# A change to a kernel

A Trainium2 kernel in raw Bass. Each change is traced through the code before it is run; then its result is given, and at the end why.

## The inputs

From the reference program:

~~~python
kernel_name = 'mk_cond_resid_d2_seqx_r4_64bf8c'
~~~

The reference program's inputs, by name, type and shape:

~~~text
x: float32 [16, 256, 512]
cond_2048: float32 [16, 512]
L0_cond_W_emb: float32 [512, 1024]
L0_cond_b_emb: float32 [1024]
L0_cond_g_norm: float32 [512]
L0_cond_W_qkv: float32 [512, 1536]
L0_cond_g_q: float32 [32]
L0_cond_g_k: float32 [32]
L0_cond_W_out: float32 [512, 512]
L1_cond_W_ih: float32 [512, 1536]
L1_cond_W_hh: float32 [512, 1536]
L1_cond_b_ih: float32 [1536]
L1_cond_b_hh: float32 [1536]
~~~

## The kernel

This version passes the check below. Parts that the changes do not touch are left out, as marked.

~~~python
from contextlib import ExitStack
import concourse.bass as bass
from concourse import mybir
F32 = mybir.dt.float32
F32R = mybir.dt.float32r
BF16 = mybir.dt.bfloat16
ALU = mybir.AluOpType
ACT = mybir.ActivationFunctionType
AXX = mybir.AxisListType.X
NB = 16
T = 256
D = 512
NH = 16
DH = 32
KC = 4
ST = 8
NT = T // ST
NU = NB * 8
EPS = 1e-6
ADDR = 16512
SPACE = 212832
PASS = [("rows", 1, 0), ("rows", 1, 1)]
for _b in range(NB):
# ... lines 24 to 28 left out
    if _n < NB:
        PASS += [("turn", _n, 0, 1), ("project", _n, 0, 0), ("turn", _n, 1, 1), ("project", _n, 1, 0), ("turn", _n, 0, 0),
                 ("project", _n, 0, 2), ("turn", _n, 1, 0), ("project", _n, 1, 2)]
    if _m < NB:
        PASS += [("rows", _m, 0), ("rows", _m, 1)]
    PASS += [("out", _b, 0)]
BANK = {p: (7, 3)[k % 2] for k, p in enumerate(PASS)}
# ... lines 36 to 55 stand in the diff
        base = [ADDR]
        def sb(name, shape, dt=F32):
            n = 2 if dt == BF16 else 4
            for k in shape[1:]:
                n *= k
            h = nc.alloc_sbuf_tensor_at(name, shape, dt, offset=base[0])
            base[0] += (n + 31) // 32 * 32
            assert base[0] <= ADDR + SPACE, name
            return h[:]
        ident = sb("ident", [128, 128])
# ... lines 66 to 81 left out
        bias = sb("bias", [128, 3 * D])
        a_w = base[0]
        wqh = sb("wqh", [128, KC, 3 * D], F32R)
        wql = sb("wql", [128, KC, 3 * D], F32R)
        a_st = base[0]
        st = [(sb(f"kst{e}", [128, 4, 2, KC, 128], F32R), sb(f"qst{e}", [128, 4, 2, KC, 128], F32R)) for e in range(2)]
        a_kh = base[0]
        kh, kl, qh, ql = (sb(n, [128, 2, KC, 128], F32R) for n in ("kh", "kl", "qh", "ql"))
        a_xf = base[0]
        xf = sb("xf", [128, 2, T])
        a_xh = base[0]
        xh = sb("xh", [128, KC, T], F32R)
        xl = sb("xl", [128, KC, T], F32R)
        a_xb = base[0]
        xb = sb("xb", [128, 2, D])
        raw = sb("raw", [128, 2, D])
        a_wo = base[0]
        wo_h = sb("wo_h", [128, KC, D], F32R)
        a_wl = base[0]
        wo_l = sb("wo_l", [128, KC, D], F32R)
        oh = sb("oh", [128, KC, T], F32R)
        ol = sb("ol", [128, KC, T], F32R)
        xres = sb("xres", [128, D])
        x1s = sb("x1s", [128, D])
        V = sb("V", [128, 2, 2, D])
        a_sq = base[0]
        sq = sb("sq", [128, 2, D])
        a_P = base[0]
        P = sb("P", [128, 2, 4, T])
        PT = sb("PT", [128, 4, 2, 128])
        base[0] = a_st
# ... lines 113 to 118 left out
        E = sb("E", [128, NB])
        assert base[0] <= a_kh
        base[0] = a_P
        bhh = sb("bhh", [128, 3 * D])
        base[0] = a_wl
        wout = sb("wout", [128, KC, D])
        base[0] = a_w
        whh = sb("whh", [128, KC, 3 * D])
        wih_h = sb("wih_h", [128, KC, 3 * D], F32R)
        assert base[0] <= a_st
        wst = sb("wst", [128, KC, 3 * D])
        base[0] = a_st
        wih_l = sb("wih_l", [128, KC, 3 * D], F32R)
        x1h, x1l = (sb(n, [128, 2, KC, 128], F32R) for n in ("x1h", "x1l"))
# ... lines 133 to 162 stand in the diff
        base[0] = a_sq
        hG = sb("hG", [128, 2, 128])
        hT = sb("hT", [128, 128])
        x1n1 = sb("x1n1", [128, D])
        x1n = [x1n0, x1n1]
        assert base[0] <= a_P
        ps = ctx.enter_context(nc.psum_tensor("ps", [128, 8, 512], F32))
        pS = [ps[:, k, :].rearrange("p (j t) -> p j t", t=T) for k in range(3)]
        pP = ps[:, 4:6, :].rearrange("p a (j k t) -> p (a j) k t", j=2, k=2)
        pO = [ps[:, 6, 128 * e:128 * e + 128] for e in range(2)]
        pR = [ps[:, 6, 256 + 128 * e:384 + 128 * e] for e in range(2)]
        pM = ps[:, 7, :]
        F = [ps[:, 3, :], ps[:, 4, :], ps[:, 5, :]]
        pss = ps[:, 6, 0:2 * KC * NB].rearrange("p (m b) -> p m b", b=NB)
        whg = whh.rearrange("p c (g n) -> p c g n", g=3)
        def sem(name):
            return ctx.enter_context(nc.semaphore(name))
        s_x, s_xr, s_lc, s_lwe, s_lwo, s_bl = (sem(n) for n in ("x", "xres", "consts", "wemb", "wout", "biases"))
        s_lw = {g: sem(f"wqkv{g}") for g in range(3)}
        s_id, s_cT, s_cTs, s_cp, s_cd, s_ca, s_ss, s_aff, s_ws, s_wsd, s_woh, s_wi, s_bias = (
            sem(n) for n in ("ident", "cond_turned", "cond_kept", "cond_proj", "cond_low", "cond_high", "ss", "aff", "wq_high",
                             "wq_low", "wo_high", "wo_low", "bias_sum"))
        s_ssx, s_rx, s_xs, s_xT, s_xn, s_xh, s_xlo = (
            sem(n) for n in ("x_squares", "x_rsqrt", "x_scaled", "x_turned", "x_affine", "x_high", "x_low"))
        s_qkv, s_sq, s_red, s_rq, s_nrm, s_qT, s_qTs, s_kTs, s_kst, s_qst, s_v = (
            sem(n) for n in ("projected", "squared", "reduced", "rsqrt", "normed", "turned", "q_parts", "k_parts",
                             "k_stacked", "q_stacked", "v_kept"))
        s_S, s_mx, s_ex, s_ri, s_rb, s_P, s_pa, s_pd, s_rT, s_pv, s_rc, s_o, s_oh, s_ol, s_op = (
            sem(n) for n in ("scores", "maxima", "exps", "recips", "recips_wide", "p_turned", "p_low", "p_high", "recips_turned",
                             "pv", "recips_kept", "o", "o_high", "o_low", "out_proj"))
# ... lines 193 to 203 stand in the diff
            sem(n) for n in ("rz", "rn", "pre_n", "n", "parts_h", "h", "h_turned", "og"))
# ... lines 205 to 211 stand in the diff
            x_v = xscr.rearrange("(t s) b d -> t (s b) d", s=ST)
            x_j = xscr.rearrange("(t s) b (j f) -> t j b s f", s=ST, j=4)
            def load_x(b):
# ... lines 215 to 217 left out
            def stack(b, g):
                if b:
                    emptied(sp, ("turn", b, 1, g))
# ... lines 221 to 240 left out
            def x1_there(tt):
                sp.wait_ge(s_xo[tt // (NT // 2)], 16 * NB)
            def load_x1(tt):
                x1_there(tt)
                if tt >= 2:
# ... lines 246 to 280 stand in the diff
            sp.dma_start(vnat[8:12, :], g_norm.rearrange("(c p) -> c p", p=128)).then_inc(s_lc, 16)
            for j in range(4):
                sp.dma_start(vnat[12:13, 32 * j:32 * j + 32], g_q.rearrange("(o p) -> o p", o=1)).then_inc(s_lc, 16)
# ... lines 284 to 289 left out
            sp.dma_start(bias, b_ih.rearrange("(o n) -> o n", o=1).to_broadcast([128, 3 * D])).then_inc(s_bl, 16)
            sp.dma_start(bhh, b_hh.rearrange("(o n) -> o n", o=1).to_broadcast([128, 3 * D])).then_inc(s_bl, 16)
# ... lines 292 to 294 left out
            for b in range(NB):
# ... lines 296 to 306 left out
                if n < NB:
                    stack(n, 1)
                    stack(n, 0)
# ... lines 310 to 319 stand in the diff
                    load_x1(1)
                    load_gx(0)
                    load_x1(2)
# ... lines 323 to 325 left out
                if m == NB:
                    sp.wait_ge(s_kst, 256 * NB)
                    sp.wait_ge(s_qst, 256 * NB)
                    sp.wait_ge(s_qkv, 6 * NB)
# ... lines 330 to 336 stand in the diff
                        sp.dma_start(hG[32 * j:32 * j + 16, 1, :], cond[:, 128 * j:128 * j + 128]).then_inc(s_b0, 16)
                    for j in range(4):
                        w = W_hh[128 * j:128 * j + 128, :].rearrange("(c f) n -> f c n", c=KC)
                        sp.dma_start(whh[32 * j:32 * j + 32, :, 0:D], w[:, :, 2 * D:3 * D]).then_inc(s_lwh, 16)
                        sp.dma_start(whh[32 * j:32 * j + 32, :, D:3 * D], w[:, :, 0:2 * D]).then_inc(s_lwh, 16)
            o_v = out.rearrange("b (t s) (j f) -> t j b s f", s=ST, j=4)
            stored = 0
            for t in range(T):
                tt, s = t // ST, t % ST
# ... lines 346 to 355 stand in the diff
                            if pt < 2 or t > ST * (pt - 1) - 1:
                                load_g(pt)
                if s == ST - 1:
                    sp.wait_ge(s_og, t + 1)
                    for j in range(4):
                        sp.dma_start(o_v[tt, j], outG[32 * j:32 * j + 16, tt % 2, :, :]).then_inc(s_out[tt % 2], 16)
                    if tt + 2 <= stored:
# ... lines 363 to 369 stand in the diff
            def bank_free(piece):
                if EMPTIED[piece] > 1:
                    pe.wait_ge(s_ev[BANK[piece]], EMPTIED[piece] - 1)
# ... lines 373 to 376 left out
            def x_transpose(b, half, bank):
                v = ps[:, bank, :].rearrange("p (c t) -> p c t", c=2)
                pe.wait_ge(s_xs, 2 * b + 2)
                for k in range(2):
                    for i in range(2):
                        c = 2 * half + k
                        last = pe.transpose(v[:, k, 128 * i:128 * i + 128], xb[:, i, 128 * c:128 * c + 128], ident)
                last.then_inc(s_xT, 1)
            def project(b, i, g, bank):
                pB = ps[:, bank, :]
                m = slice(128 * i, 128 * i + 128)
                n = slice(g * D, (g + 1) * D)
# ... lines 389 to 391 left out
                for c in range(KC):
                    for k, (xp, wp) in enumerate(((xh, wqh), (xl, wqh), (xh, wql))):
                        last = pe.matmul(pB, xp[:, c, m], wp[:, c, n], start=(c == 0 and k == 0), stop=(c == KC - 1 and k == 2))
                last.then_inc(s_qkv, 1)
            def turn(b, i, g, bank):
                r = i
                v = ps[:, bank, :].rearrange("p (c t) -> p c t", c=KC)
                pe.wait_ge(s_nrm, nth(b, i, g) + 1)
                for c in range(KC):
                    last = pe.transpose(v[:, c, :], raw[:, r, 128 * c:128 * c + 128], ident)
                last.then_inc(s_qT, 1)
            def scores(U, h):
                b, c, i = U // 8, U % 4, U % 8 // 4
                H = 2 * U + h
# ... lines 406 to 415 left out
                for j in range(2):
                    last = pe.matmul(pS[H % 3][:, j, :], qst[:, 2 * h + j, i, c, :], kst[:, 2 * h + j, :, c, :],
                                     start=True, stop=True)
                last.then_inc(s_S, 1)
            def turn_p(U):
                for j in range(4):
# ... lines 422 to 425 left out
                    for k in range(2):
                        last = pe.transpose(pP[:, j, k, :], P[:, U % 2, j, 128 * k:128 * k + 128], ident)
                    if j % 2:
                        last.then_inc(s_P, 1)
            def times_v(U):
                b, c = U // 8, U % 4
                e2 = U % 2
# ... lines 433 to 442 left out
                for k in range(2):
                    for j in range(4):
                        h = 4 * c + j
                        last = pe.matmul(pO[e2][32 * j:32 * j + 32, :], V[:, b % 2, k, 32 * h:32 * h + 32], PT[:, j, k, :],
                                         start=(k == 0), stop=(k == 1))
                last.then_inc(s_pv, 1)
# ... lines 449 to 451 left out
                pe.transpose(pR[e2], rB, ident).then_inc(s_rT, 1)
            def out_proj(b, i):
                bank = BANK["out", b, i]
                m = slice(128 * i, 128 * i + 128)
# ... lines 456 to 458 left out
                for c in range(KC):
                    for k, (op, wp) in enumerate(((oh, wo_h), (ol, wo_h), (oh, wo_l))):
                        last = pe.matmul(ps[:, bank, :], op[:, c, m], wp[:, c, :], start=(c == 0 and k == 0),
                                         stop=(c == KC - 1 and k == 2))
                last.then_inc(s_op, 1)
            def turn_x1(tt, bank):
                v = bank.rearrange("p (c t) -> p c t", c=KC)
                pe.wait_ge(s_xl[tt % 2], 16 * (tt // 2 + 1))
                if tt:
                    pe.wait_ge(s_1c, 2 * tt)
                for c in range(KC):
                    last = pe.transpose(v[:, c, :], x1n[tt % 2][:, 128 * c:128 * c + 128], ident)
                last.then_inc(s_1T, 1)
            pe.wait_ge(s_lc, 176)
            pe.wait_ge(s_id, 2)
            for c in range(KC):
                pe.transpose(pM[:, NB * c:NB * c + NB], cnat[:, 128 * c:128 * c + 128], ident[0:NB, 0:NB])
            pe.transpose(pM[:, 128:142], vnat, ident[0:14, 0:14]).then_inc(s_cT, 1)
            pe.wait_ge(s_cTs, 2)
            pe.wait_ge(s_lwe, 16)
            for h in range(2):
                for c in range(KC):
                    last = pe.matmul(ps[32 * c:32 * c + 32, 4 + h, :], condT[:, c, :], wemb[:, c, D * h:D * h + D],
                                     start=True, stop=True)
                last.then_inc(s_cp, 1)
            pe.wait_ge(s_cTs, 4)
            for m in range(2 * KC):
                if m % KC == 0:
                    pe.wait_ge((s_cd, s_ca)[m // KC], 1)
                last = pe.matmul(pss[:, m, :], V[:, 1, m // KC, 128 * (m % KC):128 * (m % KC) + 128], E, start=True, stop=True)
            last.then_inc(s_ss, 1)
# ... lines 490 to 495 left out
            turn(0, 0, 1, 0)
            turn(0, 1, 1, 1)
            for i in range(2):
# ... lines 499 to 501 left out
                turn(0, i, 0, i)
# ... lines 503 to 505 left out
            def passed(piece):
                kind, *a = piece
                bank_free(piece)
                if kind == "project":
                    project(*a, BANK[piece])
                elif kind == "turn":
                    turn(*a, BANK[piece])
                elif kind == "rows":
# ... lines 514 to 516 left out
            def first_gate(g):
                bank = (7, 3, 7)[g]
                if g == 0:
                    emptied(pe, ("out", NB - 1, 0))
                    pe.wait_ge(s_1c, 2)
                    pe.wait_ge(s_wsl, 3 * KC)
                elif g == 2:
                    pe.wait_ge(s_gb, 1)
                for c in range(KC):
                    for m, (xp, wp) in enumerate(((x1h, wih_h), (x1l, wih_h), (x1h, wih_l))):
                        last = pe.matmul(ps[:, bank, :], xp[:, 0, c, :], wp[:, c, g * D:(g + 1) * D],
                                         start=(c == 0 and m == 0), stop=(c == KC - 1 and m == 2))
                last.then_inc(s_g, 1)
            scores(0, 0)
            scores(0, 1)
            for U in range(NU):
# ... lines 533 to 536 left out
                if n < NB:
                    if u == 0:
                        passed(("project", n, 0, 1))
                    elif u == 2:
                        passed(("turn", n, 0, 1))
# ... lines 542 to 561 left out
                if n < NB:
                    if u == 0:
                        passed(("project", n, 1, 1))
                    elif u == 2:
                        passed(("turn", n, 1, 1))
                    elif u == 3:
                        passed(("turn", n, 0, 0))
                    elif u == 4:
                        passed(("turn", n, 1, 0))
# ... lines 571 to 575 left out
                if n == NB:
                    if u == 4:
                        passed(("out", b, 0))
                    elif u == 5:
                        emptied(pe, ("out", b - 1, 1))
                        turn_x1(0, ps[:, 3, :])
# ... lines 582 to 598 stand in the diff
                pe.wait_ge(s_pa, NU)
# ... lines 600 to 624 stand in the diff
                        last = pe.matmul(ps[32 * j:32 * j + 32, q, 0:192], hT[:, 32 * c:32 * c + 32],
                                         whg[:, c, :, 128 * j + 64 * q:128 * j + 64 * q + 64],
                                         start=False, stop=(c == KC - 1), skip_group_check=True)
                    if c == KC - 1:
                        last.then_inc(s_sum[q], 1)
# ... lines 630 to 641 stand in the diff
                v.wait_ge(s_rx, 2 * b + 2)
                for i in range(2):
                    v.tensor_scalar(xb[:, i, :], xb[:, i, :], rx[:, i:i + 1], None, ALU.mult).then_inc(s_xs, 1)
            def affine(b, half, bank):
                r = ps[:, bank, :].rearrange("p (c t) -> p c t", c=2)
# ... lines 647 to 651 left out
                for k in range(2):
                    c = 2 * half + k
                    done = v.tensor_scalar(xf[:, k, :], r[:, k, :], Aff[:, c, b:b + 1], Shf[:, c, b:b + 1], ALU.mult, ALU.add)
                done.then_inc(*((s_ev[bank], 1) if b else (s_xn, 1)))
            def squares(b, i, g):
# ... lines 657 to 660 left out
                v.tensor_reduce(ssq[:, i, :], sq[:, i, :].rearrange("p (h d) -> p h d", d=DH), AXX, ALU.add).then_inc(s_red, 1)
            def normalize(b, i, g):
                k = nth(b, i, g)
                rv = raw[:, i, :].rearrange("p (h d) -> p h d", d=DH)
                src = rv if b else ps[:, 2 + k, :].rearrange("p (h d) -> p h d", d=DH)
# ... lines 666 to 668 left out
                v.tensor_tensor(rv, src, rq[:, i, :].unsqueeze(2).to_broadcast([128, NH, DH]), ALU.mult).then_inc(s_nrm, 1)
            def parts(b, i, g, bank):
                r = ps[:, bank, :].rearrange("p (c t) -> p c t", c=KC)
# ... lines 672 to 674 left out
                if g == 0:
                    v.tensor_scalar(qh[:, i, :, :], r, gqs, None, ALU.mult).then_inc(s_qTs, 1)
                    v.wait_ge(s_qTs, 2 * b + i + 1)
                    low = v.scalar_tensor_tensor(out=ql[:, i, :, :], in0=r, scalar=gqs, in1=qh[:, i, :, :].bitcast(F32),
                                                 op0=ALU.mult, op1=ALU.subtract)
                else:
                    v.tensor_copy(kh[:, i, :, :], r).then_inc(s_kTs, 1)
                    v.wait_ge(s_kTs, 2 * b + i + 1)
                    low = v.tensor_tensor(kl[:, i, :, :], r, kh[:, i, :, :].bitcast(F32), ALU.subtract)
                low.then_inc(s_ev[bank] if b else s_low0[g], 1)
            def maxima(U, h):
                H = 2 * U + h
# ... lines 687 to 700 left out
            def low(U):
                c, i = U % 4, U % 8 // 4
                q = slice(128 * i, 128 * i + 128)
                v.wait_ge(s_oh, U + 1)
                v.tensor_tensor(ol[:, c, q], rTs[:, U % 2, :], oh[:, c, q].bitcast(F32), ALU.subtract).then_inc(s_ol, 1)
            def out_sum(b, i):
# ... lines 707 to 713 left out
                v.tensor_tensor(x1s, ps[:, BANK["out", b, i], :], xres, ALU.add).then_inc(s_ev[BANK["out", b, i]], 1)
            def wih_low(g, c):
                n = slice(g * D, (g + 1) * D)
                v.wait_ge(s_wsp, KC * g + c + 1)
                v.tensor_tensor(wih_l[:, c, n], wst[:, c, n], wih_h[:, c, n].bitcast(F32), ALU.subtract).then_inc(s_wsl, 1)
            def x1_low(tt, bank):
                r = bank.rearrange("p (c t) -> p c t", c=KC)
                v.wait_ge(s_1c, 2 * tt + 1)
                v.tensor_tensor(x1l[:, tt % 2, :, :], r, x1h[:, tt % 2, :, :].bitcast(F32), ALU.subtract).then_inc(s_1c, 1)
            def keep_gate(tt, g, bank):
                e2 = tt % 2
# ... lines 725 to 736 stand in the diff
            v.wait_ge(s_id, 3)
            v.tensor_copy(condT[:, :, 0:NB], pM[:, 0:KC * NB].rearrange("p (c b) -> p c b", c=KC)).then_inc(s_cTs, 1)
            v.tensor_tensor(E2, ident[:, 0:64].rearrange("p (a b) -> p a b", b=32)[:, :, 0:NB],
                            ident[:, 64:128].rearrange("p (a b) -> p a b", b=32)[:, :, 0:NB], ALU.add).then_inc(s_cTs, 1)
            v.wait_ge(s_cTs, 3)
            v.tensor_tensor(E, E2[:, 0, :], E2[:, 1, :], ALU.add).then_inc(s_cTs, 1)
            v.wait_ge(s_cp, 1)
            v.tensor_copy(V[:, 1, 0, :], ps[:, 4, :]).then_inc(s_cd, 1)
            v.wait_ge(s_ss, 1)
            v.wait_ge(s_cTs, 1)
            v.tensor_tensor(Aff, pss[:, 0:KC, :], vT[:, 0:KC].unsqueeze(2).to_broadcast([128, KC, NB]), ALU.add).then_inc(s_aff, 1)
            v.tensor_tensor(Shf, pss[:, KC:2 * KC, :], vT[:, KC:2 * KC].unsqueeze(2).to_broadcast([128, KC, NB]),
                            ALU.add).then_inc(s_aff, 1)
# ... lines 750 to 753 left out
            v.scalar_tensor_tensor(out=Aff, in0=Aff, scalar=1.0, in1=vT[:, 8:12].unsqueeze(2).to_broadcast([128, KC, NB]),
                                   op0=ALU.add, op1=ALU.mult).then_inc(s_aff, 1)
            for k, g in enumerate((1, 0, 2)):
                n = slice(g * D, (g + 1) * D)
                v.wait_ge(s_ws, k + 1)
                v.tensor_tensor(wql[:, :, n], wstage[:, :, n], wqh[:, :, n].bitcast(F32), ALU.subtract).then_inc(s_wsd, 1)
# ... lines 760 to 775 left out
            for c in range(KC):
                v.tensor_tensor(wout[:, c, 128 * c:128 * c + 128], wout[:, c, 128 * c:128 * c + 128], ident, ALU.add).then_inc(s_wi, 1)
            v.wait_ge(s_woh, 1)
            v.tensor_tensor(wo_l, wout, wo_h.bitcast(F32), ALU.subtract).then_inc(s_wi, 1)
            v.wait_ge(s_bl, 32)
            v.tensor_tensor(bias[:, 0:2 * D], bias[:, 0:2 * D], bhh[:, 0:2 * D], ALU.add).then_inc(s_bias, 1)
            maxima(0, 0)
            maxima(0, 1)
            for U in range(NU):
# ... lines 785 to 789 left out
                if n == NB and 0 <= k < 3 * KC:
                    wih_low(k // KC, k % KC)
                if u == 1 and b:
                    out_sum(b - 1, 1)
                if n < NB:
                    if u == 1:
                        normalize(n, 0, 1)
                    elif u == 2:
                        normalize(n, 1, 1)
                        parts(n, 0, 1, BANK["turn", n, 0, 1])
# ... lines 800 to 803 left out
                    elif u == 5 and m < NB:
                        x_scale(m)
                    elif u == 6:
# ... lines 807 to 818 stand in the diff
                    maxima(U + 1, 1)
                if n == NB and 0 <= k + 1 < 3 * KC:
                    wih_low((k + 1) // KC, (k + 1) % KC)
                if n < NB:
                    if u == 0:
                        squares(n, 0, 1)
                    elif u == 2:
                        squares(n, 0, 0)
                        parts(n, 1, 1, BANK["turn", n, 1, 1])
                    elif u == 3:
                        squares(n, 1, 0)
                        parts(n, 0, 0, BANK["turn", n, 0, 0])
                    elif u == 4:
                        parts(n, 1, 0, BANK["turn", n, 1, 0])
                elif u == 2:
                    v.wait_ge(s_b0, 64)
                    v.transpose(hT, hG[:, 1, :]).then_inc(s_hc, 1)
                elif u == 6:
                    keep_gate(0, 0, ps[:, 7, :])
# ... lines 838 to 846 left out
                v.tensor_copy(rB.rearrange("p (j d) -> p j d", j=4),
                              rinv[:, U % 2, :].unsqueeze(2).to_broadcast([128, 4, DH])).then_inc(s_rb, 1)
# ... lines 849 to 854 left out
                if n == NB and 0 <= k + 2 < 3 * KC:
                    wih_low((k + 2) // KC, (k + 2) % KC)
# ... lines 857 to 862 left out
                elif n == NB and u == 5:
                    x1_low(0, ps[:, 3, :])
                elif n == NB and u == 6:
                    keep_gate(0, 1, ps[:, 3, :])
            scale(NU - 1)
# ... lines 868 to 874 stand in the diff
                    v.wait_ge(s_tr, 2 * t + q + 1)
                    v.scalar_tensor_tensor(out=v_v[:, q, :], in0=v_rz[:, q, 0:64], scalar=1.0, in1=ps[:, q, 0:64],
                                           op0=ALU.add, op1=ALU.mult).then_inc(s_u, 1)
                def one_less_z(q):
                    v.tensor_scalar(v_c[:, q, :], v_rz[:, q, 64:128], -0.5, 0.5, ALU.mult, ALU.add)
                def before_n(q):
                    v.wait_ge(s_u, 2 * t + q + 1)
                    v.scalar_tensor_tensor(out=v_w[:, q, :], in0=v_v[:, q, :], scalar=0.5, in1=gi[:, f[q]],
                                           op0=ALU.mult, op1=ALU.add).then_inc(s_w, 1)
                def z_times_h(q):
                    v.scalar_tensor_tensor(out=v_h[:, q, :], in0=v_rz[:, q, 64:128], scalar=1.0, in1=h_old[:, f[q]],
                                           op0=ALU.add, op1=ALU.mult)
                def new_part(q):
                    v.wait_ge(s_n, 2 * t + q + 1)
                    v.tensor_tensor(v_n[:, q, :], v_n[:, q, :], v_c[:, q, :], ALU.mult).then_inc(s_d, 1)
                def new_h(q):
                    v.wait_ge(s_d, 2 * t + q + 1)
                    v.scalar_tensor_tensor(out=h_new[:, f[q]], in0=v_h[:, q, :], scalar=0.5, in1=v_n[:, q, :],
                                           op0=ALU.mult, op1=ALU.add).then_inc(s_h, 1)
                def turn_h(q):
                    if t < T - 1:
                        v.wait_ge(s_h, 2 * t + q + 1)
                        v.transpose(hT[:, f[q]], h_new[:, f[q]]).then_inc(s_hc, 1)
                r_times_n(0)
                if t >= 2:
                    v.wait_ge(s_og, t - 1)
# ... lines 901 to 923 stand in the diff
            def square(b):
                s.wait_ge(s_x, 16 * (b + 1))
                if b:
# ... lines 927 to 933 left out
            def x_high(b, half):
                h = slice(2 * half, 2 * half + 2)
# ... lines 936 to 940 left out
                s.copy(xh[:, h, :], xf).then_inc(s_xh, 1)
            def keep_raw(b, i, g):
                k = nth(b, i, g)
                bank = BANK["project", b, i, g]
                s.wait_ge(s_qkv, 6 * b + k - 4 * b + 1)
                s.wait_ge(s_qT, k - 1)
                s.copy(raw[:, i, :], ps[:, bank, :]).then_inc(s_ev[bank], 1)
# ... lines 948 to 950 left out
            def keep_v(b, i):
                bank = BANK["project", b, i, 2] if b else 2 + i
# ... lines 953 to 955 left out
                s.copy(V[:, b % 2, i, :], ps[:, bank, :]).then_inc(s_ev[bank] if b else s_v, 1)
            def exps(U, h):
                H = 2 * U + h
# ... lines 959 to 965 left out
                for j in (2 * h, 2 * h + 1):
                    last = s.activation(P[:, U % 2, j, :], pS[H % 3][:, j % 2, :], ACT.Exp, bias=nmx[:, U % 2, j:j + 1],
                                        accum_out=rsum[:, U % 2, j:j + 1])
                last.then_inc(s_ex, 1)
            def keep_recips(U):
# ... lines 971 to 973 left out
                s.copy(rTs[:, U % 2, :], pR[U % 2]).then_inc(s_rc, 1)
            def wih_high(g, c):
                n = slice(g * D, (g + 1) * D)
                s.wait_ge(s_lwi[g], 16)
                s.copy(wih_h[:, c, n], wst[:, c, n]).then_inc(s_wsp, 1)
            def x1_high(tt, bank):
                s.wait_ge(s_1T, tt + 1)
                if tt == 0:
                    s.wait_ge(s_lwi[2], 16)
# ... lines 983 to 992 stand in the diff
            for k, g in enumerate((1, 0, 2)):
                n = slice(g * D, (g + 1) * D)
                s.wait_ge(s_lw[g], 16)
                s.copy(wqh[:, :, n], wstage[:, :, n]).then_inc(s_ws, 1)
# ... lines 997 to 1000 left out
            for k in range(4):
# ... lines 1002 to 1004 left out
                s.activation(sq[:, k % 2, :], ps[:, 2 + k, :], ACT.Square).then_inc(s_sq, 1)
# ... lines 1006 to 1010 left out
            s.copy(wo_h, wout).then_inc(s_woh, 1)
            exps(0, 0)
            exps(0, 1)
            for U in range(NU):
# ... lines 1015 to 1017 left out
                if n == NB and 0 <= k < 3 * KC:
                    wih_high(k // KC, k % KC)
# ... lines 1020 to 1033 left out
                    keep_recips(U - 1)
                if U + 1 < NU:
                    exps(U + 1, 0)
                if n == NB and 0 <= k + 1 < 3 * KC:
# ... lines 1038 to 1045 stand in the diff
                s.copy(PT[:, 0:2, :, :], pP[:, 0:2, :, :]).then_inc(s_pa, 1)
                if U + 1 < NU:
                    exps(U + 1, 1)
                if n == NB and 0 <= k + 2 < 3 * KC:
                    wih_high((k + 2) // KC, (k + 2) % KC)
                if m < NB and u == 2:
                    square(m)
                elif m < NB and u == 5:
# ... lines 1054 to 1076 stand in the diff
                g_.wait_ge(s_ssx, 2 * b + 2)
                g_.tensor_scalar(msx, ssx, 1.0 / D, EPS, ALU.mult, ALU.add).then_inc(s_rx, 1)
                g_.wait_ge(s_rx, 2 * b + 1)
                if b:
                    g_.wait_ge(s_xs, 2 * b)
                else:
                    g_.wait_ge(s_id, 4)
                g_.tensor_tensor(rx, msx, mh[:, 0:2], ALU.pow).then_inc(s_rx, 1)
            def x_low(b, half):
                h = slice(2 * half, 2 * half + 2)
                g_.wait_ge(s_xh, 2 * b + half + 1)
                g_.tensor_tensor(xl[:, h, :], xf, xh[:, h, :].bitcast(F32), ALU.subtract).then_inc(s_xlo, 1)
            def rsqrt(b, i, g):
                k = nth(b, i, g)
                g_.wait_ge(s_red, k + 1)
                g_.tensor_scalar(msq[:, i, :], ssq[:, i, :], 1.0 / DH, EPS, ALU.mult, ALU.add).then_inc(s_rq, 1)
                g_.wait_ge(s_rq, 2 * k + 1)
                if k >= 2:
                    g_.wait_ge(s_nrm, k - 1)
# ... lines 1096 to 1109 stand in the diff
                             channel_multiplier=1).then_inc(s_id, 1)
            g_.memset(condT, 0.0).then_inc(s_id, 1)
            g_.memset(mh, -0.5).then_inc(s_id, 1)
            rsqrt_x(0)
# ... lines 1114 to 1122 left out
            for b in range(NB):
# ... lines 1124 to 1134 left out
                if m == NB:
                    g_.wait_ge(s_kst, 256 * NB)
                    g_.wait_ge(s_qst, 256 * NB)
                    g_.wait_ge(s_qkv, 6 * NB)
# ... lines 1139 to 1165 stand in the diff
                        g_.wait_ge(s_S, 2 * NU)
                    clear(1, 2 * t, 2)
_INS = ['x', 'cond_2048', 'L0_cond_W_emb', 'L0_cond_b_emb', 'L0_cond_g_norm', 'L0_cond_W_qkv', 'L0_cond_g_q',
        'L0_cond_g_k', 'L0_cond_W_out', 'L1_cond_W_ih', 'L1_cond_W_hh', 'L1_cond_b_ih', 'L1_cond_b_hh']
_OUTS = [((16, 256, 512), 'float32')]
def kernel(**inputs):
# ... lines 1172 to 1177 left out
    for name in _INS:
        a = _np.ascontiguousarray(inputs[name])
        arrays[f"in_{name}_dram"] = a
        args.append(nc.dram_tensor(f"in_{name}_dram", a.shape, _mybir.dt.from_np(a.dtype), kind="ExternalInput").ap())
    for i, (shape, dtype) in enumerate(_OUTS):
        dt = _mybir.dt.from_np(_np.dtype(dtype))
        args.append(nc.dram_tensor(f"out_{i}_dram", shape, dt, kind="ExternalOutput").ap())
# ... lines 1185 to 1188 left out
~~~

## The check

Each version is built for the chip and then run in the instruction-level simulator with its race detector on. The run must end, and the outputs must be finite and agree with the reference within bounds. A version can fail by a data race, a semaphore race, a deadlock, NaN or inf, wrong values, a read of memory that it has not written, or a refusal by the build. The simulator fills memory that was never written with NaN and refuses most reads of bytes that still belong to an earlier tile.

## Change 1, to the kernel above

~~~diff
--- before.py
+++ after.py
@@ -36,20 +36,21 @@
 EMPTIED = {p: k // 2 + 1 for k, p in enumerate(PASS)}
 BANK["out", NB - 1, 1] = 7
 EMPTIED["out", NB - 1, 1] = EMPTIED["out", NB - 1, 0] + 1
-PIECES = 24 * (NT - 1)
+GP = 3 * KC
+PIECES = 3 * GP * (NT - 1)
 START = [0, 0]
 for _t in range(1, T):
     _d = START[-1]
-    START.append(min(_d + (5 if _d < 24 else 4 if _d < 3 * _t + 12 else 3), PIECES))
+    START.append(min(_d + (7 if _d < 3 * GP else 6 if 2 * _d < 9 * _t + 72 else 4 + _t % 2), PIECES))
 assert START[-1] == PIECES
 def pieces(t):
     for k in range(START[t], START[t + 1]):
-        tt, p = 1 + k // 24, k % 24
-        yield tt, p // 8, p // 4 % 2, p % 4, p == 20 and tt + 1 < NT
+        tt, p = 1 + k // (3 * GP), k % (3 * GP)
+        yield tt, p // GP, p % GP, p == 30 and tt + 1 < NT
 def nth(b, i, g):
     return 4 * b + 2 * (1 - g) + i
 def cond_resid_kernel(nc, x, cond, W_emb, b_emb, g_norm, W_qkv, g_q, g_k, W_out, W_ih, W_hh, b_ih, b_hh, out):
-    gscr = nc.dram_tensor("gscr", [NT, 128, 4, 5, 128], F32, kind="Internal").ap()
+    gscr = nc.dram_tensor("gscr", [NT, 128, 4, 3, 128], F32, kind="Internal").ap()
     xscr = nc.dram_tensor("xscr", [T, NB, D], F32, kind="Internal").ap()
     with ExitStack() as ctx:
         arena = ctx.enter_context(nc.sbuf_tensor("arena", [128, SPACE // 4], F32))
@@ -133,30 +134,19 @@
         a_st1 = a_st + 2 * 16384
         assert base[0] <= a_st1
         base[0] = a_st1
-        GI1 = sb("GI1", [128, ST, 5, 128], F32R)
+        GI1 = sb("GI1", [128, ST, 5, 128])
         outG = sb("outG", [128, 2, ST, 128])
         assert base[0] <= a_kh
         base[0] = a_kh
-        GI0 = sb("GI0", [128, ST, 5, 128], F32R)
-        a_nat = [base[0], a_wo]
-        nat0 = sb("nat0", [128, 5, D])
+        GI0 = sb("GI0", [128, ST, 5, 128])
+        nat0 = sb("nat0", [128, 3, D])
         x1n0 = sb("x1n0", [128, D])
-        pair = sb("pair", [128, 128], F32R)
-        BN = sb("BN", [128, 128], F32R)
+        BN = sb("BN", [128, 128])
         assert base[0] <= a_wo
         base[0] = a_wo
-        nat1 = sb("nat1", [128, 5, D])
+        nat1 = sb("nat1", [128, 3, D])
         assert base[0] <= a_wo + 16384
         nat = [nat0, nat1]
-        base[0] = a_nat[0]
-        natr0 = sb("natr0", [128, 4, D], F32R)
-        base[0] = a_nat[1]
-        natr1 = sb("natr1", [128, 4, D], F32R)
-        natr = [natr0, natr1]
-        base[0] = a_nat[0]
-        bnf = sb("bnf", [128, 128])
-        pairf = sb("pairf", [128, 128])
-        bnl = sb("bnl", [128, 128], F32R)
         GI = [GI0, GI1]
         base[0] = a_P
         v_rz, v_v, v_w, v_n, v_c, v_h = (sb(f"v{k}", [128, 2, 128 if k == 0 else 64]) for k in range(6))
@@ -193,11 +183,11 @@
         s_ev = {3: sem("bank3_empty"), 7: sem("bank7_empty")}
         s_low0 = [sem("q_low0"), sem("k_low0")]
         s_xo = [sem("x1_out0"), sem("x1_out1")]
-        s_bz, s_bb, s_b0, s_bn, s_bnl, s_lwh, s_wsp, s_wsl = (
-            sem(n) for n in ("pool_setup", "bn_load", "h0_load", "bn_parts", "bn_low", "whh", "wih_high", "wih_low"))
+        s_bz, s_bb, s_b0, s_lwh, s_wsp, s_wsl = (
+            sem(n) for n in ("pool_setup", "bn_load", "h0_load", "whh", "wih_high", "wih_low"))
         s_lwi = [sem(f"wih{g}") for g in range(3)]
-        s_1T, s_1c, s_g, s_gb, s_gh, s_gx = (
-            sem(n) for n in ("x1_turned", "x1_parts", "gate", "gate_kept", "gate_high", "gate_low"))
+        s_1T, s_1c, s_g, s_gb, s_sd = (
+            sem(n) for n in ("x1_turned", "x1_parts", "gate", "gate_kept", "seeded"))
         s_xl, s_st, s_gl, s_out = ([sem(f"{n}{e}") for e in range(2)] for n in ("x1_load", "gate_out", "gate_in", "h_out"))
         s_sum = [sem("sum0"), sem("sum1")]
         s_tr, s_u, s_w, s_n, s_d, s_h, s_hc, s_og = (
@@ -205,7 +195,7 @@
         def emptied(eng, piece):
             eng.wait_ge(s_ev[BANK[piece]], EMPTIED[piece])
         def loaded(eng, tt):
-            eng.wait_ge(s_gl[tt % 2], 192 * (tt // 2 + 1))
+            eng.wait_ge(s_gl[tt % 2], 128 * (tt // 2 + 1))
         block = ctx.enter_context(nc.Block())
         @block.sync
         def _(sp):
@@ -246,35 +236,25 @@
                     sp.wait_ge(s_1T, tt - 1)
                 sp.dma_start(x1n[tt % 2], x_v[tt]).then_inc(s_xl[tt % 2], 16)
             def load_gx(tt):
-                g = GI[tt % 2].bitcast(F32)
                 x1_there(tt)
-                sp.wait_ge(s_bz, (11, 19)[tt % 2])
+                sp.wait_ge(s_bz, (9, 17)[tt % 2])
                 if tt >= 2:
                     sp.wait_ge(s_og, ST * (tt - 1))
                     sp.wait_ge(s_h, 2 * ST * (tt - 1))
                 for j in range(4):
-                    sp.dma_start(g[32 * j:32 * j + 16, :, 4, :], x_j[tt, j]).then_inc(s_gl[tt % 2], 16)
+                    sp.dma_start(GI[tt % 2][32 * j:32 * j + 16, :, 4, :], x_j[tt, j]).then_inc(s_gl[tt % 2], 16)
             def load_g(tt):
                 v = gscr[tt].rearrange("(s b) j g f -> j b s (g f)", s=ST)
-                g = GI[tt % 2].bitcast(F32)
                 if tt:
                     load_gx(tt)
-                sp.wait_ge(s_st[tt % 2], 80 * (tt // 2 + 1))
+                sp.wait_ge(s_st[tt % 2], 48 * (tt // 2 + 1))
                 for j in range(4):
-                    sp.dma_start(g[32 * j:32 * j + 16, :, 1:4, :].rearrange("p s g f -> p s (g f)"),
-                                 v[j, :, :, 0:384]).then_inc(s_gl[tt % 2], 16)
-                    sp.dma_start(g[32 * j + 16:32 * j + 32, :, 1:3, :].rearrange("p s g f -> p s (g f)"),
-                                 v[j, :, :, 384:640]).then_inc(s_gl[tt % 2], 16)
+                    sp.dma_start(GI[tt % 2][32 * j:32 * j + 16, :, 1:4, :].rearrange("p s g f -> p s (g f)"),
+                                 v[j]).then_inc(s_gl[tt % 2], 16)
             def store_gate(tt, g):
                 e2 = tt % 2
-                if g == 2:
-                    sp.wait_ge(s_gb, 3 * tt + 3)
-                    sp.dma_start(gscr[tt, :, :, 2, :], nat[e2][:, 4, :].rearrange("p (j f) -> p j f", j=4)).then_inc(s_st[e2], 16)
-                    return
-                sp.wait_ge(s_gx, 2 * tt + g + 1)
-                for m, k in ((g, g), (2 + g, 3 + g)):
-                    sp.dma_start(gscr[tt, :, :, k, :],
-                                 natr[e2].bitcast(F32)[:, m, :].rearrange("p (j f) -> p j f", j=4)).then_inc(s_st[e2], 16)
+                sp.wait_ge(s_gb, 3 * tt + g + 1)
+                sp.dma_start(gscr[tt, :, :, g, :], nat[e2][:, g, :].rearrange("p (j f) -> p j f", j=4)).then_inc(s_st[e2], 16)
             load_x(0)
             sp.dma_start(cnat, cond).then_inc(s_lc, 16)
             sp.dma_start(vnat[0:8, :], b_emb.rearrange("(c p) -> c p", p=128)).then_inc(s_lc, 16)
@@ -310,10 +290,6 @@
                     store_x1(b, 0)
                     load_residual(b, 1)
                 else:
-                    sp.wait_ge(s_bn, 2)
-                    for j in range(4):
-                        q = slice(32 * j + 16, 32 * j + 32)
-                        sp.dma_start(BN[q].bitcast(F32), bnl[q].bitcast(F32)).then_inc(s_bnl, 16)
                     store_x1(b, 0)
                     load_residual(b, 1)
                     load_x1(0)
@@ -330,7 +306,7 @@
                     sp.wait_ge(s_qT, 4 * NB)
                     sp.wait_ge(s_red, 4 * NB)
                     for j in range(4):
-                        sp.dma_start(bnf[32 * j:32 * j + 32, :], b_hh[2 * D + 128 * j:2 * D + 128 * j + 128]
+                        sp.dma_start(BN[32 * j:32 * j + 32, :], b_hh[2 * D + 128 * j:2 * D + 128 * j + 128]
                                      .rearrange("(o n) -> o n", o=1).to_broadcast([32, 128])).then_inc(s_bb, 16)
                     sp.wait_ge(s_bz, 1)
                     for j in range(4):
@@ -346,10 +322,10 @@
                 if t == 0:
                     load_x1(3)
                     store_x1(NB - 1, 1)
-                for pt, g, h, c, turn in pieces(t):
+                for pt, g, k, turn in pieces(t):
                     if turn and pt + 3 < NT:
                         load_x1(pt + 3)
-                    if (h, c) == (1, KC - 1):
+                    if k == GP - 1:
                         store_gate(pt, g)
                         if g == 2:
                             stored = pt
@@ -363,7 +339,7 @@
                         load_g(tt + 2)
             for e in range(2):
                 sp.wait_ge(s_out[e], 64 * (NT // 2))
-                sp.wait_ge(s_st[e], 80 * (NT // 2))
+                sp.wait_ge(s_st[e], 48 * (NT // 2))
                 sp.wait_ge(s_xo[e], 16 * NB)
         @block.tensor
         def _(pe):
@@ -582,17 +558,11 @@
                     elif u == 6:
                         first_gate(1)
             times_v(NU - 1)
-            def inject(t):
-                gi = GI[t // ST % 2][:, t % ST, :, :]
-                if t % ST == 0:
-                    loaded(pe, t // ST)
+            def first_seed():
+                loaded(pe, 0)
+                phase_a_done()
                 for q in range(2):
-                    if t == 0:
-                        phase_a_done()
-                        pe.wait_ge(s_bz, 3)
-                    else:
-                        pe.wait_ge(s_u, 2 * t + q - 1)
-                    pe.matmul(ps[:, q, 0:192], pair, gi[:, 0:3, 64 * q:64 * q + 64], start=True, stop=False,
+                    pe.matmul(ps[:, q, 0:192], ident, GI0[:, 0, 0:3, 64 * q:64 * q + 64], start=True, stop=False,
                               skip_group_check=True)
             def phase_a_done():
                 pe.wait_ge(s_ex, 2 * NU)
@@ -600,25 +570,29 @@
                 pe.wait_ge(s_pd, NU)
                 pe.wait_ge(s_ol, NU)
                 pe.wait_ge(s_gb, 3)
-            def gate_piece(tt, g, h, c):
+            def gate_piece(tt, g, k):
                 G = 3 * (tt - 1) + g
-                n = slice(256 * h, 256 * h + 256)
-                if c == 0 and h == 0:
+                c = k // 3
+                xp, wp = ((x1h, wih_h), (x1l, wih_h), (x1h, wih_l))[k % 3]
+                if k == 0:
                     pe.wait_ge(s_1c, 2 * tt + 2)
                     if G >= 2:
                         pe.wait_ge(s_gb, G + 2)
-                for m, (xp, wp) in enumerate(((x1h, wih_h), (x1l, wih_h), (x1h, wih_l))):
-                    last = pe.matmul(F[G % 2][:, n], xp[:, tt % 2, c, :], wp[:, c, g * D + 256 * h:g * D + 256 * h + 256],
-                                     start=(c == 0 and m == 0), stop=(c == KC - 1 and m == 2))
-                if (h, c) == (1, KC - 1):
+                last = pe.matmul(F[G % 2], xp[:, tt % 2, c, :], wp[:, c, g * D:(g + 1) * D], start=(k == 0), stop=(k == GP - 1),
+                                 skip_group_check=True)
+                if k == GP - 1:
                     last.then_inc(s_g, 1)
-            inject(0)
+            first_seed()
             for t in range(T):
                 for q, c in ((0, 0), (0, 1), (1, 0), (0, 2), (0, 3), (1, 1), (1, 2), (1, 3)):
                     if (q, c) == (0, 0):
+                        if t:
+                            pe.wait_ge(s_sd, 2 * t - 1)
+                        else:
+                            pe.wait_ge(s_lwh, 128)
                         pe.wait_ge(s_hc, 2 * t if t else 1)
-                        if t == 0:
-                            pe.wait_ge(s_lwh, 128)
+                    elif (q, c) == (1, 0) and t:
+                        pe.wait_ge(s_sd, 2 * t)
                     elif (q, c) == (0, 2) and t:
                         pe.wait_ge(s_hc, 2 * t + 1)
                     for j in range(4):
@@ -630,12 +604,10 @@
                 if t == 0:
                     turn_x1(1, F[2])
                     passed(("out", NB - 1, 1))
-                for pt, g, h, c, turned in pieces(t):
+                for pt, g, k, turned in pieces(t):
                     if turned:
                         turn_x1(pt + 1, F[2])
-                    gate_piece(pt, g, h, c)
-                if t < T - 1:
-                    inject(t + 1)
+                    gate_piece(pt, g, k)
         @block.vector
         def _(v):
             def x_scale(b):
@@ -725,12 +697,11 @@
                 v.wait_ge(s_g, 3 * tt + g + 1)
                 if tt == 0 and g == 0:
                     v.wait_ge(s_bias, 1)
-                    v.wait_ge(s_bnl, 64)
                 elif tt == 1 and g == 0:
                     v.wait_ge(s_op, 2 * NB)
                 elif tt >= 2 and g == 0:
-                    v.wait_ge(s_st[e2], 80 * (tt // 2))
-                v.tensor_tensor(nat[e2][:, 4 if g == 2 else 2 + g, :], bank, bias[:, g * D:(g + 1) * D], ALU.add).then_inc(s_gb, 1)
+                    v.wait_ge(s_st[e2], 48 * (tt // 2))
+                v.tensor_tensor(nat[e2][:, g, :], bank, bias[:, g * D:(g + 1) * D], ALU.add).then_inc(s_gb, 1)
             x_scale(0)
             v.wait_ge(s_cT, 1)
             v.tensor_copy(vT, pM[:, 128:142]).then_inc(s_cTs, 1)
@@ -807,12 +778,6 @@
                         if m < NB:
                             affine(m, 1, BANK["rows", m, 1])
                         out_sum(b, 0)
-                elif u == 2:
-                    v.wait_ge(s_bb, 64)
-                    v.tensor_copy(BN, bnf).then_inc(s_bn, 1)
-                    v.wait_ge(s_bn, 1)
-                    v.wait_ge(s_bz, 3)
-                    v.tensor_tensor(bnl, bnf, BN.bitcast(F32), ALU.subtract).then_inc(s_bn, 1)
                 elif u == 7:
                     keep_gate(0, 2, ps[:, 7, :])
                 if U + 1 < NU:
@@ -868,7 +833,7 @@
             high(NU - 1)
             low(NU - 1)
             for t in range(T):
-                gi = GI[t // ST % 2].bitcast(F32)[:, t % ST, 3, :]
+                gi = GI[t // ST % 2][:, t % ST, 3, :]
                 h_old, h_new = hG[:, (t + 1) % 2, :], hG[:, t % 2, :]
                 f = [slice(0, 64), slice(64, 128)]
                 def r_times_n(q):
@@ -901,23 +866,23 @@
                 one_less_z(0)
                 before_n(0)
                 z_times_h(0)
+                new_part(0)
+                new_h(0)
                 r_times_n(1)
+                turn_h(0)
                 one_less_z(1)
-                new_part(0)
                 before_n(1)
-                new_h(0)
                 z_times_h(1)
-                turn_h(0)
                 new_part(1)
                 new_h(1)
                 turn_h(1)
                 if t == 0:
                     x1_low(1, F[2])
                     out_sum(NB - 1, 1)
-                for pt, g, h, c, turned in pieces(t):
+                for pt, g, k, turned in pieces(t):
                     if turned:
                         x1_low(pt + 1, F[2])
-                    if (h, c) == (1, KC - 1):
+                    if k == GP - 1:
                         keep_gate(pt, g, F[(3 * (pt - 1) + g) % 2])
         @block.scalar
         def _(s):
@@ -983,10 +948,6 @@
                 if tt >= 2:
                     s.wait_ge(s_g, 3 * (tt - 1))
                 s.copy(x1h[:, tt % 2, :, :], bank.rearrange("p (c t) -> p c t", c=KC)).then_inc(s_1c, 1)
-            def gate_high(tt, g):
-                e2 = tt % 2
-                s.wait_ge(s_gb, 3 * tt + g + 1)
-                s.copy(natr[e2][:, g, :], nat[e2][:, 2 + g, :]).then_inc(s_gh, 1)
             square(0)
             s.wait_ge(s_cp, 2)
             s.copy(V[:, 1, 1, :], ps[:, 5, :]).then_inc(s_ca, 1)
@@ -1038,8 +999,6 @@
                     wih_high((k + 1) // KC, (k + 1) % KC)
                 if n < NB and u == 0:
                     keep_raw(n, 1, 1)
-                elif n == NB and u == 6:
-                    gate_high(0, 0)
                 s.wait_ge(s_P, 2 * U + 1)
                 if U:
                     s.wait_ge(s_pv, U)
@@ -1054,23 +1013,33 @@
                     x_high(m, 0)
                 elif n == NB and u == 5:
                     x1_high(0, ps[:, 3, :])
-                elif n == NB and u == 6:
-                    gate_high(0, 1)
             keep_recips(NU - 1)
             for t in range(T):
-                for q in range(2):
+                def gates(q):
                     s.wait_ge(s_sum[q], t + 1)
                     s.activation(v_rz[:, q, :], ps[:, q, 64:192], ACT.Tanh, scale=0.5).then_inc(s_tr, 1)
-                for q in range(2):
+                def tanh_n(q):
                     s.wait_ge(s_w, 2 * t + q + 1)
                     s.activation(v_n[:, q, :], v_w[:, q, :], ACT.Tanh).then_inc(s_n, 1)
+                def seed(q):
+                    if t == T - 1:
+                        return
+                    if q == 0 and (t + 1) % ST == 0:
+                        loaded(s, (t + 1) // ST)
+                    s.wait_ge(s_u, 2 * t + q + 1)
+                    s.copy(ps[:, q, 0:192].rearrange("p (g f) -> p g f", g=3),
+                           GI[(t + 1) // ST % 2][:, (t + 1) % ST, 0:3, 64 * q:64 * q + 64]).then_inc(s_sd, 1)
+                gates(0)
+                tanh_n(0)
+                gates(1)
+                seed(0)
+                tanh_n(1)
+                seed(1)
                 if t == 0:
                     x1_high(1, F[2])
-                for pt, g, h, c, turned in pieces(t):
+                for pt, g, k, turned in pieces(t):
                     if turned:
                         x1_high(pt + 1, F[2])
-                    if (h, c) == (1, KC - 1) and g < 2:
-                        gate_high(pt, g)
         @block.gpsimd
         def _(g_):
             def rsqrt_x(b):
@@ -1096,14 +1065,8 @@
                 g_.tensor_tensor(rq[:, i, :], msq[:, i, :], mh, ALU.pow).then_inc(s_rq, 1)
             def clear(e2, k, n):
                 g = GI[e2][:, k:k + n]
-                g_.memset(g[:, :, 1:5, :].bitcast(F32), 0.0).then_inc(s_bz, 1)
-                g_.wait_ge(s_bz, 3 + 8 * e2 + k + 1)
-                g_.tensor_copy(g[:, :, 0, :], BN.bitcast(F32).unsqueeze(1).to_broadcast([128, n, 128])).then_inc(s_bz, 1)
-            def gate_low(tt, g):
-                e2 = tt % 2
-                k = 2 + g
-                g_.wait_ge(s_gh, 2 * tt + g + 1)
-                g_.tensor_tensor(natr[e2][:, k, :], nat[e2][:, k, :], natr[e2][:, g, :].bitcast(F32), ALU.subtract).then_inc(s_gx, 1)
+                g_.memset(g[:, :, 1:5, :], 0.0).then_inc(s_bz, 1)
+                g_.tensor_copy(g[:, :, 0, :], BN.unsqueeze(1).to_broadcast([128, n, 128])).then_inc(s_bz, 1)
             g_.memset(ident, 0.0).then_inc(s_id, 1)
             g_.wait_ge(s_id, 1)
             g_.affine_select(out=ident, in_=ident, compare_op=ALU.not_equal, fill=1.0, base=0, pattern=[[-1, 128]],
@@ -1139,27 +1102,18 @@
                     g_.wait_ge(s_qT, 4 * NB)
                     g_.wait_ge(s_red, 4 * NB)
                     g_.memset(hG, 0.0).then_inc(s_bz, 1)
-                    g_.affine_select(out=pairf, in_=ident, compare_op=ALU.not_equal, fill=1.0, base=-16, pattern=[[-1, 128]],
-                                     channel_multiplier=1).then_inc(s_bz, 1)
-                    g_.wait_ge(s_bz, 2)
-                    g_.tensor_copy(pair, pairf).then_inc(s_bz, 1)
                 if n == NB:
-                    g_.wait_ge(s_bnl, 64)
+                    g_.wait_ge(s_bb, 64)
                     for k in range(4):
                         clear(0, 2 * k, 2)
-                    gate_low(0, 0)
-                    gate_low(0, 1)
             for t in range(T):
                 tt, k = t // ST, t % ST
-                for pt, g, h, c, turned in pieces(t):
-                    if (h, c) == (1, KC - 1) and g < 2:
-                        gate_low(pt, g)
                 g_.wait_ge(s_h, 2 * t + 2)
                 if k == 0:
                     loaded(g_, tt)
                     if tt >= 2:
                         g_.wait_ge(s_out[tt % 2], 64 * (tt // 2))
-                g_.tensor_tensor(outG[:, tt % 2, k, :], hG[:, t % 2, :], GI[tt % 2].bitcast(F32)[:, k, 4, :],
+                g_.tensor_tensor(outG[:, tt % 2, k, :], hG[:, t % 2, :], GI[tt % 2][:, k, 4, :],
                                  ALU.add).then_inc(s_og, 1)
                 if t < 4:
                     if t == 0:
~~~

### Trace

1. Hunks in order.
- Schedule: `GP = 12`, `PIECES`, `START`, `pieces` now yields `(tt, g, k, turn)`.
- `gscr` goes from 5 planes to 3.
- SBUF: GI0, GI1 and BN become F32; nat0 and nat1 have 3 planes; pair, natr, bnf and bnl are gone.
- Semaphores: `s_bn, s_bnl, s_gh, s_gx` dropped, `s_sd` added; `s_gl` unit 128, `s_st` unit 48.
- sync: load_gx thresholds 9/17, new load_g and store_gate, b_hh goes straight to BN.
- tensor: `first_seed`, gate_piece of one 512-column matmul, `s_sd` waits, no inject.
- vector: new keep_gate index, bn split removed, step order changed.
- scalar: interleaved gates/tanh_n, and `seed` writes PSUM banks 0 and 1.
- gpsimd: clear loses a wait, pair setup and gate_low gone.

2. Schedule. PIECES = 36·31 = 1116. START[1] = 0, then +7 for t = 1..6 gives START[7] = 42. From t = 7, +6 holds while 2d = 12t < 9t+72, so until t = 24 with d = 144. Then +4 (148 at t = 25), 296 < 297 gives 154 at t = 26, and after that 4 or 5, average 4.5, with d at about 4.5t+36. That reaches 1116 near t = 240, and `min` caps it. The assert holds.

3. Are gates ready in time? Tile pt is needed by seed(0) at t = 8pt-1, ahead of that iteration's pieces, so START[8pt-1] ≥ 36pt is required. pt = 1: 42 ≥ 36. pt = 2: START[15] = 90 ≥ 72. Middle, t = 127: about 607 ≥ 576. pt = 31: START[247] = 1116 = 36·31. Ready.

4. SBUF map from a_kh: kh, kl, qh, ql 0–16384; xf to 18432; xh to 22528; xl to 26624; xb to 30720; raw to 34816. New: GI0 0–20480, nat0 to 26624, x1n0 to 28672, BN to 29184, below a_wo. BN and x1n0 now lie in xb. Does a reader of xb remain? The BN DMA follows `sp.wait_ge(s_qkv, 6 * NB)`; the last project needs xh, which comes from affine, which needs the x transposes of xb. The scale and square precede those. The chain closes it for BN, and x1n0 is loaded later on the same queue. nat0 is written after `s_g`, behind every project in PE order; nat1 after `s_op` 2·NB.

5. BN and clear. Four DMAs give `s_bb` 64, awaited by gpsimd before clear. Counts on `s_bz`: hG memset 1, four clears of 2 give 9, clears at t = 0..3 give 17; load_gx waits for 9 or 17. The lost wait stood between a memset of planes 1:5 and a copy into plane 0: disjoint bytes, and the copy reads only BN. Each BN partition holds its b_hh slice, so plane 0 is the n-gate hidden bias once. Nothing later overwrites BN before the GI1 clears.

6. Load and store counts. store_gate adds 16 per gate, 48 per tile, and waits `s_gb` 3tt+g+1, matching keep_gate. keep_gate for tt = 2 waits 48, exactly tile 0's stores. Per tile `s_gl` gets 4·16 from load_gx and 4·16 from load_g: 128. Shapes: `v[j]` is [16, 8, 384], destination planes 1:4 are [16, 8, 384]. Planes r, z, n land in 1, 2, 3; whg order n, r, z matches planes 0, 1, 2. Tail: 48·16 per parity.

7. Late loads: tile pt is loaded either at block end t = 8(pt-1)-1 if already stored, or at completion when t ≥ 8(pt-1). The two cases exclude each other. pt = 1 completes at t = 6; its wait for `s_bz` 17 needs only gpsimd's t = 3.

8. Gate pieces. `k == 0` starts, `k == 11` stops, 512 fp32 is one bank. G = 0 uses bank 3, G = 1 bank 4; `phase_a_done` waits `s_gb` 3, `s_pa`, `s_pd`. G ≥ 2 waits `s_gb` G+2, meaning 3 plus G-1 kept gates, so G-2 has left its bank. The turn at p = 30 precedes x1_high(pt+1), which waits `s_g` 3pt: tile pt-1 is done with that x1h slot.

9. Do start=False matmuls add onto a ScalarE write? The Trainium skill's PSUM page states ScalarE writes neither set nor clear has_written, and a matmul without first_mm accumulates where the bit is set. `first_seed` writes ps[:, q, 0:192] on 128 partitions with start=True, setting those bits in banks 0 and 1. Later TensorE writers of those banks are only the step matmuls with start=False; gates use 3, 4, turns 5, the last out piece 7. The bits stay set, so each seed is added onto. The copy is fp32 to PSUM, legal for ScalarE. The first seed is an fp32 identity product; ident is complete long before, so dropping `s_bz` 3 loses nothing.

10. Bank hazards around seed. At t = 0, gates(0) waits `s_sum[0]` 1, r_times_n(0) waits `s_tr` 1 and raises `s_u` to 1, seed(0) waits `s_u` 1 and raises `s_sd` to 1. At t = 1 PE waits `s_sd` ≥ 1 for q = 0 and ≥ 2 at (1, 0). At t = 100: seeds of step 99 give 199 and 200, awaited as 2t-1 and 2t. At t = 255 seed returns and no later wait exists. PE, vector and scalar never share bank 0 or 1 unordered.

11. Vector/scalar cycle? Vector: before_n(0) raises `s_w` 2t+1, then new_part(0) waits `s_n` 2t+1. Scalar: gates(0), tanh_n(0), gates(1). Vector needs `s_tr` 2t+2 only after new_h(0). No cycle. `seed(0)` in front of tanh_n(1) may wait on loads, but step 3 places those in earlier iterations.

12. hT WAR: q = 1 still reads hT columns 32:64 at (1, 1), after `s_sum[0]`. turn_h(0) now follows r_times_n(1), which waits for gates(1) and so `s_sum[1]`. Covered. v_c reaches new_part through before_n's `s_w` and `s_n`; v_h reaches new_h through `s_d`, raised by an instruction behind z_times_h in VectorE's FIFO. v_rz rewriting at t+1 waits for sums that need turn_h(1).

13. GI reuse: load_gx(tt+2) waits `s_h` 16(tt+1); that h needs sums behind `s_sd` of the block's last seed, so ScalarE's GI reads are ordered. Vector's plane 3 read is ordered by loaded → `s_sd` → sum → `s_tr`. For tile 0, PE's `loaded(pe, 0)` precedes all sums.

14. Weighing: no open hazard remains. The riskiest access is the ScalarE seed in PSUM, closed by `s.wait_ge(s_u, 2 * t + q + 1)`, PE's `s_sd` waits and the bits set in first_seed. The residual doubt is how strictly accumulation after a stopped group is treated, with `skip_group_check=True` present. Forecast: the version should pass.

Verdict before the run: it passes the check (chance of passing: 84 in 100).

### Result

The version passed the check.

## Why change 1 passed

A near version failed with a data race:

~~~text
RaceCondition: Single-core race (core 0)
READ(v4_118) without proper synchronization with prior op WRITE(v4_118) which is DVE instruction #1453, but this READ is only synchronized with DVE instructions through #1452.
Prior Instruction I-22682 : DVE TensorScalarPtr out=[dt.float32@v4_118_set+64:[[128, 128], [1, 64]]] in=[dt.float32@v0_114_set+192:[[256, 128], [1, 64]], -0.5, 0.5] op0=AluOpType.mult reverse0=False op1=AluOpType.add reverse1=False apply_transpose=False is_tensor_scalar_addr=False is_scalar_tensor_tensor=False is_tensor_tensor_scan=False negate_second_output=False 
[cut]
~~~

From that version to this one:

~~~diff
--- before.py
+++ after.py
@@ -871,6 +871,6 @@
                 r_times_n(1)
                 turn_h(0)
+                one_less_z(1)
                 before_n(1)
-                one_less_z(1)
                 z_times_h(1)
                 new_part(1)
~~~

The easiest break was `v_c` for q = 1. `one_less_z(q)` writes `v_c[:, q, :]` and increments no semaphore, while `new_part(q)` reads it after only `v.wait_ge(s_n, 2 * t + q + 1)`. That count comes from `tanh_n(q)`, which waits for `s_w`, raised by `before_n(q)`. The wait therefore covers vector instructions up to `before_n(q)` and none behind it. Here `one_less_z(1)` stands before `before_n(1)`, so the chain covers its write.

The near version had `before_n(1)` first. Its message names the write by `-0.5, 0.5`, output `v4_118` at +64 and input `v0_114` at +192: `v_c` and the z half of `v_rz` for q = 1. That write is DVE #1453, while the read is synchronized only through #1452, which is likely `before_n(1)`. The reader is likely `new_part(1)`.

The rule comes from the message: an earlier place in the same queue does not order a write before a read; a wait must reach it, or an explicit drain must stand between. The Trainium skill's VectorE page agrees that the DRAIN does not make a same-engine read-after-write safe. It also says one intervening op removed the stale read in its measurements, and `z_times_h(1)` intervened here, so harm on a chip is not settled (not run).

`z_times_h(1)` may follow `before_n(1)`, because `new_h(1)` waits for `s_d`, raised by the later `new_part(1)`.

The trace in hindsight. The forecast was right. Step 12 decided it: "v_c reaches new_part through before_n's s_w and s_n" is the chain the near version broke. It did not spell out that this holds only with `one_less_z(1)` ahead of `before_n(1)`, and step 14 ranked the ScalarE seed as the riskiest access instead.

Recounted: `START[7]` is 42, `START[15]` 90, `START[26]` 154, `START[127]` 608 against "about 607", and `START[247]` 1116.

Step 14's doubt about accumulation onto the ScalarE seed with `skip_group_check=True` is settled for the build and simulator. For the chip it rests on the PSUM page and is not run.

To carry over. When vector steps are reordered around a cross-engine round trip, check that each write without its own increment stands before the instruction whose increment starts the chain its reader waits on, or is covered by a later one the reader also waits for.
